# A change to a kernel

A Trainium2 kernel in Tile for eight cores. Each change is traced through the code before it is run; then its result is given, and at the end why.

## The inputs

From the reference program:

~~~python
kernel_name = 'mk_flamingo_gated_d1_seqx_r8_b4b61e'
~~~

The reference program's inputs, by name, type and shape, before any split over the cores:

~~~text
x: bfloat16 [16, 128, 128]
ctx_2048: bfloat16 [16, 128, 256]
mask_BxS2_fk1: bfloat16 [16, 128]
g_xattn: bfloat16 [1]
g_ffn: bfloat16 [1]
L0_xattn_W_src: bfloat16 [256, 256]
L0_xattn_b_src: bfloat16 [256]
L0_xattn_W_tgt: bfloat16 [128, 128]
L0_xattn_b_tgt: bfloat16 [128]
L0_xattn_W_out: bfloat16 [128, 256]
L0_xattn_b_out: bfloat16 [128]
L0_ffn_w1: bfloat16 [8, 352, 128]
L0_ffn_w2: bfloat16 [8, 128, 352]
L0_ffn_w3: bfloat16 [8, 352, 128]
L0_ffn_new_w1: bfloat16 [1, 352, 128]
L0_ffn_new_w2: bfloat16 [1, 128, 352]
L0_ffn_new_w3: bfloat16 [1, 352, 128]
L0_ffn_gate_weight: bfloat16 [8, 128]
L0_ffn_new_gate_weight: bfloat16 [1, 128]
L0_ffn_gate_bias: bfloat16 [1]
~~~

## The kernel

This version passes the check below.

~~~python
import concourse.bass as bass
import concourse.tile as tile
from concourse import mybir
BF = mybir.dt.bfloat16
F32 = mybir.dt.float32
F32R = mybir.dt.float32r
ALU = mybir.AluOpType
ACTF = mybir.ActivationFunctionType
AX = mybir.AxisListType
NEG = -1.0e30
def input_shard_spec():
    s = ("core_a", "core_b", "hbm")
    return {
        "x": (s, None, None),
        "ctx_2048": (s, None, None),
        "mask_BxS2_fk1": (s, None),
    }
class InOrder:
    def __init__(self, tc, eng):
        self.tc, self.eng = tc, eng
    def __getattr__(self, name):
        f = getattr(self.eng, name)
        def call(*a, **k):
            ins = f(*a, **k)
            self.tc.keep_in_program_order(ins)
            return ins
        return call
def kernel(tc, ins, outs):
    nc = tc.nc
    out = outs[0][:]
    ins = {k: v[tuple(slice(None) for _ in v.shape)] for k, v in ins.items()}
    NE, HID = 9, 352
    HO = (0, 128, HID - 128)
    POOL, SP = nc.gpsimd, nc.sync
    PE, DVE, ACT = InOrder(tc, nc.tensor), InOrder(tc, nc.vector), InOrder(tc, nc.scalar)
    BS = [slice(0, 128), slice(128, 256)]
    with (
        tc.sbuf_pool(name="c", bufs=1) as cp,
        tc.sbuf_pool(name="hs", bufs=8) as hp,
        tc.psum_pool(name="px", bufs=1) as px,
        tc.psum_pool(name="ps", bufs=2) as pp,
        nc.allow_non_contiguous_dma(reason="small"),
    ):
        T = lambda shape, dt, name: cp.tile(shape, dt, name=name)
        P = lambda shape, dt, name: pp.tile(shape, dt, name=name, tag="b")
        two = lambda shape, dt, name: [T(shape, dt, f"{name}{b}") for b in range(2)]
        ACT.preload_act_table_set('natural_log_exp_and_others')
        x_sb = T([128, 2, 128], BF, "x_sb")
        SP.dma_start(out=x_sb[:], in_=ins["x"].rearrange("b t d -> t b d"))
        Ws = T([128, 2, 256], BF, "Ws")
        nc.scalar.dma_start(out=Ws[:], in_=ins["L0_xattn_W_src"].rearrange("(c o) f -> o c f", c=2))
        cn = T([128, 2, 256], BF, "cn")
        SP.dma_start(out=cn[:], in_=ins["ctx_2048"].rearrange("b s f -> s b f"))
        mrow = T([128, 256], BF, "mrow")
        nc.scalar.dma_start(out=mrow[:], in_=ins["mask_BxS2_fk1"].rearrange("b s -> (b s)").partition_broadcast(128))
        Wt = T([128, 128], BF, "Wt")
        SP.dma_start(out=Wt[:], in_=ins["L0_xattn_W_tgt"])
        gg = two([128, 1], BF, "gg")
        for k, nm in enumerate(("g_xattn", "g_ffn")):
            nc.scalar.dma_start(out=gg[k][:], in_=ins[nm].partition_broadcast(128))
        Wo = T([128, 256], BF, "Wo")
        nc.scalar.dma_start(out=Wo[:], in_=ins["L0_xattn_W_out"])
        w1T = T([128, 8, HID], BF, "w1T")
        w3T = T([128, 8, HID], BF, "w3T")
        w2T = T([128, 3, 8, 128], BF, "w2T")
        for wT, nm in ((w1T, "L0_ffn_w1"), (w3T, "L0_ffn_w3")):
            SP.dma_start_transpose(out=wT[:].rearrange("p e h -> p (e h)").unsqueeze(1),
                                   in_=ins[nm].rearrange("e h d -> (e h) d"))
        w2f = ins["L0_ffn_w2"].rearrange("e d h -> (e d) h")
        SP.dma_start_transpose(out=w2T[:, 0:2].rearrange("p c e d -> p c (e d)"), in_=w2f[:, 0:256])
        SP.dma_start_transpose(out=w2T[:, 2:3].rearrange("p c e d -> p c (e d)"), in_=w2f[:, HO[2]:HID])
        rows = T([1, 512], BF, "rows")
        gb = T([1, 16], BF, "gb")
        bmask = T([128, 8], F32, "bmask")
        ident = T([128, 128], BF, "ident")
        gates = T([16, 128], BF, "gates")
        POOL.memset(ident[:], 1.0)
        POOL.affine_select(out=ident[:], in_=ident[:], pattern=[[1, 128]], base=0,
                           channel_multiplier=-1, compare_op=ALU.is_equal, fill=0.0)
        POOL.dma_start(out=rows[:, 256:384], in_=ins["L0_xattn_b_tgt"].unsqueeze(0))
        POOL.dma_start(out=rows[:, 0:256], in_=ins["L0_xattn_b_src"].unsqueeze(0))
        POOL.memset(bmask[:], 1.0)
        POOL.affine_select(out=bmask[:], in_=bmask[:], pattern=[[-16, 8]], base=0,
                           channel_multiplier=1, compare_op=ALU.is_ge, fill=0.0)
        POOL.affine_select(out=bmask[:], in_=bmask[:], pattern=[[16, 8]], base=15,
                           channel_multiplier=-1, compare_op=ALU.is_ge, fill=0.0)
        POOL.dma_start(out=rows[:, 384:512], in_=ins["L0_xattn_b_out"].unsqueeze(0))
        DVE.memset(gates[:], 0.0)
        POOL.dma_start(out=gates[0:8, :], in_=ins["L0_ffn_gate_weight"])
        POOL.dma_start(out=gates[8:9, :], in_=ins["L0_ffn_new_gate_weight"])
        DVE.memset(gb[:], 0.0)
        POOL.dma_start(out=gb[:, 8:9], in_=ins["L0_ffn_gate_bias"].unsqueeze(0))
        nat = {}
        for nm in ("w1", "w3"):
            nat[nm] = T([128, 3, 128], BF, "n" + nm)
            src = ins["L0_ffn_new_" + nm].rearrange("e h d -> (e h) d")
            POOL.dma_start(out=nat[nm][:, 0:2, :], in_=src[0:256].rearrange("(c p) d -> p c d", c=2))
            POOL.dma_start(out=nat[nm][:, 2, :], in_=src[HO[2]:HID])
        nat["w2"] = T([128, HID], BF, "nw2")
        POOL.dma_start(out=nat["w2"][:], in_=ins["L0_ffn_new_w2"].rearrange("e d h -> (e d) h"))
        POOL.memset(w2T[0:32, 2, :, :], 0.0)
        warm = T([128, 512], BF, "warm")
        DVE.memset(warm[:], 0.0)
        onesp = T([128, 128], BF, "onesp")
        DVE.memset(onesp[:], 1.0)
        ones = onesp[0:1, :]
        onesf = T([1, 128], F32, "onesf")
        DVE.memset(onesf[:], 1.0)
        ebase = T([128, 2], F32, "ebase")
        DVE.memset(ebase[:], 0.36787944117144233)
        mhalf = T([128, 1], F32, "mhalf")
        DVE.memset(mhalf[:], -0.5)
        epsc = T([128, 1], F32, "epsc")
        DVE.memset(epsc[:], 1e-5)
        vaug = two([128, 8, 17], BF, "vaug")
        DVE.memset(vaug[0][:], 1.0)
        DVE.memset(vaug[1][:], 1.0)
        identf = T([128, 128], F32, "identf")
        DVE.tensor_copy(identf[:], ident[:])
        negrow = T([128, 256], BF, "negrow")
        negcol = T([128, 2], F32, "negcol")
        mcolf = T([128, 2], F32, "mcolf")
        emask = T([128, 2], F32, "emask")
        tg = two([128, 1], F32, "tg")
        xn = two([128, 128], F32, "xn")
        xnT = two([128, 128], F32, "xnT")
        qT = two([128, 128], F32R, "qT")
        K2 = two([128, 2, 128], F32R, "K2")
        negmax = two([128, 8], BF, "negmax")
        pT = two([128, 8, 128], BF, "pT")
        uT = two([128, 128], F32, "uT")
        cw = two([128, NE], F32, "cw")
        x1nT = two([128, 128], BF, "x1nT")
        x1nTf = two([128, 128], F32, "x1nTf")
        gateT = T([128, 16], F32, "gateT")
        WsT = T([128, 2, 256], BF, "WsT")
        ctxT = two([128, 256], BF, "ctxT")
        WtT = T([128, 128], F32, "WtT")
        WoT = T([128, 2, 128], F32, "WoT")
        bo = T([1, 128], F32, "bo")
        newT = {}
        att = [px.tile([128, 512], F32, name=f"att{j}") for j in range(4)]
        x1w = [px.tile([128, 512], F32, name=f"x1_{b}") for b in range(2)]
        x1 = [t[:, 0:128] for t in x1w]
        def spin(n, w=512):
            for _ in range(n):
                PE.matmul(x1w[1][:, 0:w], warm[:, 0:128], warm[:, 0:w], start=True, stop=True)
        mvs = {}
        def ln1_stats(b):
            st = T([128, 6], F32, f"st{b}")
            DVE.bn_stats(st[:], x_sb[:, b, :])
            mv = T([128, 2], F32, f"mv{b}")
            DVE.bn_aggr(mv[:], st[:])
            rs = T([128, 1], F32, f"rs{b}")
            ACT.activation(rs[:], mv[:, 1:2], ACTF.Ln, bias=epsc[:])
            ACT.activation(rs[:], rs[:], ACTF.Exp, scale=-0.5)
            mvs[b] = (mv, rs)
        def ln1_apply(b):
            mv, rs = mvs[b]
            DVE.tensor_scalar(xn[b][:], x_sb[:, b, :], mv[:, 0:1], rs[:], ALU.subtract, ALU.mult)
        def xnt(b):
            xps = P([128, 128], F32, "xps")
            PE.transpose(xps[:], xn[b][:], identf[:])
            DVE.tensor_copy(xnT[b][:], xps[:])
        def qproj(b):
            qps = P([128, 128], F32, "qps")
            PE.matmul(qps[:], rows[:, 256:384], ones, start=True, stop=False)
            PE.matmul(qps[:], WtT[:], xnT[b][:], start=False, stop=True)
            DVE.tensor_tensor(qT[b][:], qps[:], mrow[:, BS[b]], ALU.mult)
        def mask_row(b, j):
            PE.matmul(att[j][:, 0:256].rearrange("p (a s) -> p a s", a=2), onesp[32 * j:32 * j + 1, :],
                      negrow[32 * j:32 * j + 1, BS[b]].unsqueeze(1).to_broadcast([1, 2, 128]),
                      start=True, stop=False, skip_group_check=True)
        def raw(b, j):
            r = slice(32 * j, 32 * j + 32)
            PE.matmul(att[j][:, 0:256].rearrange("p (a s) -> p a s", a=2), qT[b][r, :], K2[b][r, :, :],
                      start=False, stop=True, skip_group_check=True)
            for a in range(2):
                PE.matmul(att[j][:, 256 + a * 128:384 + a * 128], K2[b][r, a, :], qT[b][r, :],
                          start=False, stop=False, skip_group_check=True)
        def rowmax(b, j):
            DVE.tensor_reduce(negmax[b][:, 2 * j:2 * j + 2], att[j][:, 0:256].rearrange("p (a s) -> p a s", a=2),
                              AX.X, ALU.max, negate=True)
        def sub_exp(b, j):
            for a in range(2):
                h = 2 * j + a
                PE.matmul(att[j][:, 256 + a * 128:384 + a * 128],
                          negmax[b][:, h:h + 1].to_broadcast([128, 128]), ident[:],
                          start=False, stop=True, skip_group_check=True)
            ACT.activation(pT[b][:, 2 * j:2 * j + 2, :].rearrange("p a t -> p (a t)"),
                           att[j][:, 256:512], ACTF.Exp, bias=negcol[:, b:b + 1], scale=0.25)
        avs = {}
        def weigh(b, j):
            if j == 0:
                avs[b] = P([128, 8, 17], F32, "av")
            for h in (2 * j, 2 * j + 1):
                PE.matmul(avs[b][:, h, :], pT[b][:, h, :], vaug[b][:, h, :], start=True, stop=True)
        def resid(b):
            PE.matmul(x1[b], ident[:], x_sb[:, b, :], start=True, stop=False, skip_group_check=True)
            PE.matmul(x1[b], onesf[:], bo[:], start=False, stop=False, skip_group_check=True)
            PE.matmul(x1[b], xnT[b][:], WoT[:, 0, :], start=False, stop=False, skip_group_check=True)
        upd = two([128, 8, 16], F32, "upd")
        def normalize(b):
            rz = T([128, 8], F32, f"rz{b}")
            DVE.reciprocal(rz[:], avs[b][:, :, 16])
            DVE.tensor_tensor(upd[b][:], avs[b][:, :, 0:16], rz[:].unsqueeze(2).to_broadcast([128, 8, 16]), ALU.mult)
        def upd_turn(b):
            ups = P([128, 128], F32, "ups")
            PE.transpose(ups[:], upd[b][:].rearrange("p h j -> p (h j)"), identf[:])
            DVE.tensor_copy(uT[b][:], ups[:])
        def upd_out(b):
            PE.matmul(x1[b], uT[b][:], WoT[:, 1, :], start=False, stop=True, skip_group_check=True)
        def ln2_stats(b):
            st = T([128, 6], F32, f"st2{b}")
            DVE.bn_stats(st[:], x1[b])
            mv = T([128, 2], F32, f"mv2{b}")
            DVE.bn_aggr(mv[:], st[:])
            ve = T([128, 1], F32, f"ve{b}")
            DVE.tensor_scalar(ve[:], mv[:, 1:2], 1e-5, None, ALU.add)
            rs = T([128, 1], F32, f"rs2{b}")
            POOL.tensor_tensor(rs[:], ve[:], mhalf[:], ALU.pow)
            mvs[b] = (mv, rs)
        def ln2_apply(b):
            mv, rs = mvs[b]
            x1n = T([128, 128], F32, f"x1n{b}")
            DVE.tensor_scalar(x1n[:], x1[b], mv[:, 0:1], rs[:], ALU.subtract, ALU.mult)
            nps = P([128, 128], F32, "nps")
            PE.transpose(nps[:], x1n[:], identf[:])
            DVE.tensor_copy(x1nT[b][:], nps[:])
            ACT.activation(x1nTf[b][:], nps[:], ACTF.Copy)
        def route(b):
            lps = P([128, 16], F32, "lps")
            PE.matmul(lps[:, 0:NE], ones, gb[:, 0:NE], start=True, stop=False)
            PE.matmul(lps[:, 0:NE], x1nTf[b][:], gateT[:, 0:NE], start=False, stop=True)
            yield
            lg = T([128, NE], F32, f"lg{b}")
            DVE.tensor_copy(lg[:], lps[:, 0:NE])
            m8 = T([128, 8], F32, f"m8{b}")
            DVE.max(m8[:], lg[:])
            en = T([128, 2], F32, f"en{b}")
            pw = POOL.tensor_tensor(en[:], ebase[:], m8[:, 0:2], ALU.pow)
            if b == 1:
                tc.hold_ready_signals([list(range(8))], behind=pw.ins)
            yield
            i12 = T([128, 2, NE], F32, f"i12{b}")
            for k in range(2):
                DVE.tensor_scalar(i12[:, k, :], lg[:], m8[:, k:k + 1], None, ALU.is_ge)
            yield
            a = T([128, 3], F32, f"a{b}")
            DVE.tensor_scalar(a[:, 0:2], en[:], 1.0, 3.0e35, ALU.add, ALU.min)
            yield
            t = T([128, 1], F32, f"t{b}")
            DVE.scalar_tensor_tensor(t[:], a[:, 0:1], 1e-20, a[:, 1:2], ALU.mult, ALU.mult)
            DVE.tensor_tensor(a[:, 2:3], a[:, 1:2], a[:, 0:1], ALU.subtract)
            yield
            den = T([128, 1], F32, f"den{b}")
            DVE.scalar_tensor_tensor(den[:], a[:, 0:1], a[:, 1:2], t[:], ALU.add, ALU.add)
            yield
            r = T([128, 1], F32, f"r{b}")
            DVE.reciprocal(r[:], den[:])
            yield
            wk = T([128, 3], F32, f"wk{b}")
            DVE.tensor_scalar(wk[:], a[:], r[:], tg[1][:], ALU.mult, ALU.mult)
            yield
            DVE.tensor_scalar(i12[:, 1, :], i12[:, 1, :], wk[:, 0:1], None, ALU.mult)
            yield
            DVE.scalar_tensor_tensor(cw[b][:], i12[:, 0, :], wk[:, 2:3], i12[:, 1, :], ALU.mult, ALU.add)
            ready.add(b)
        ready = set()
        def new_weight(nm):
            nps = P([128, 3, 128], BF, "n" + nm + "p")
            for c in range(3):
                src = nat[nm][:, c, :] if nm != "w2" else nat[nm][:, HO[c]:HO[c] + 128]
                PE.transpose(nps[:, c, :], src, ident[:])
            newT[nm] = T([128, 3, 128], BF, "T" + nm)
            ACT.activation(newT[nm][:], nps[:], ACTF.Copy)
            if nm == "w2":
                POOL.memset(newT["w2"][0:32, 2, :], 0.0)
        live = {}
        def hidden(i):
            b, e = divmod(i, NE)
            h1, h3 = (att[2 * (i % 2) + k][:, 0:384].rearrange("p (c t) -> p c t", c=3) for k in range(2))
            for wT, nm, hps in ((w1T, "w1", h1), (w3T, "w3", h3)):
                for c in range(3):
                    w = wT[:, e, HO[c]:HO[c] + 128] if e < 8 else newT[nm][:, c, :]
                    PE.matmul(hps[:, c, :], w, x1nT[b][:], start=True, stop=True)
            live[i] = (h1, h3)
        def gate(i):
            h1, h3 = live[i]
            sl = hp.tile([128, 3, 128], BF, name="sl")
            ACT.activation(sl[:], h1, ACTF.Silu)
            H = hp.tile([128, 3, 128], BF, name="H")
            DVE.tensor_tensor(H[:], sl[:], h3, ALU.mult)
            live[i] = H
        def down(i):
            b, e = divmod(i, NE)
            H = live.pop(i)
            y = P([128, 128], F32, "y")
            for c in range(3):
                w = w2T[:, c, e, :] if e < 8 else newT["w2"][:, c, :]
                PE.matmul(y[:], H[:, c, :], w, start=(c == 0), stop=(c == 2))
            ys = hp.tile([128, 128], BF, name="ys")
            ACT.activation(ys[:], y[:], ACTF.Copy, scale=cw[b][:, e:e + 1])
            live[i] = ys
        def acc(i):
            b, e = divmod(i, NE)
            PE.matmul(x1[b], ident[:], live.pop(i)[:], start=False, stop=True, skip_group_check=True)
        def turn(ps, src):
            tp = ps.bitcast(BF)[:, 0:512].rearrange("p (c s) -> p c s", c=2)
            for c in range(2):
                for r in range(2):
                    PE.transpose(tp[:, c, r * 128:(r + 1) * 128], src[:, r, c * 128:(c + 1) * 128], ident[:])
            return tp
        def keys(b):
            for a in range(2):
                DVE.scalar_tensor_tensor(K2[b][:, a, :], kps[:, BS[b]], emask[:, a:a + 1], mrow[:, BS[b]],
                                         ALU.mult, ALU.mult)
        def tanh(k):
            ACT.activation(tg[k][:], gg[k][:], ACTF.Exp, scale=2.0)
            yield
            DVE.tensor_scalar(tg[k][:], tg[k][:], 1.0, None, ALU.add)
            yield
            DVE.reciprocal(tg[k][:], tg[k][:])
            yield
            DVE.tensor_scalar(tg[k][:], tg[k][:], -2.0, 1.0, ALU.mult, ALU.add)
            yield
        spin(5)
        ln1_stats(0)
        ln1_stats(1)
        ln1_apply(0)
        tp = turn(att[0][:], Ws)
        ACT.activation(WsT[:], tp, ACTF.Copy)
        wps = att[2][:].bitcast(BF)[:, 0:128]
        PE.transpose(wps, Wt[:], ident[:])
        ACT.activation(WtT[:], wps, ACTF.Copy)
        DVE.tensor_scalar(negrow[:], mrow[:], 0.0, NEG, ALU.is_equal, ALU.mult)
        xnt(0)
        tp = turn(att[1][:], cn)
        ACT.activation(ctxT[0][:], tp[:, 0, :], ACTF.Copy)
        DVE.tensor_copy(ctxT[1][:], tp[:, 1, :])
        mps = x1w[0][:, 0:2]
        for b in range(2):
            PE.matmul(mps[:, b:b + 1], mrow[0:1, BS[b]], ones[:, 0:1], start=True, stop=True)
        spin(1)
        qproj(0)
        kpt = P([128, 256], F32, "kps")
        kps = kpt[:]
        PE.matmul(kps, rows[:, 0:128], ones[:, 0:1].to_broadcast([1, 256]), start=True, stop=False)
        for c in range(2):
            PE.matmul(kps, WsT[:, c, 0:128], ctxT[c][:], start=False, stop=(c == 1))
        DVE.tensor_reduce(emask[:], bmask[:].rearrange("p (j a) -> p a j", a=2), AX.X, ALU.add)
        for j in range(4):
            mask_row(0, j)
        keys(0)
        vps = P([128, 2, 128], F32, "vps")
        for b in range(2):
            PE.matmul(vps[:, b, :], ones, rows[:, 128:256], start=True, stop=False)
            for c in range(2):
                PE.matmul(vps[:, b, :], ctxT[c][:, BS[b]], WsT[:, c, 128:256], start=False, stop=(c == 1))
        t0 = tanh(0)
        next(t0)
        DVE.tensor_copy(mcolf[:], mps)
        next(t0)
        for b in range(2):
            ACT.activation(vaug[b][:, :, 0:16], vps[:, b, :].rearrange("p (h j) -> p h j", h=8),
                           ACTF.Copy, scale=mcolf[:, b:b + 1])
        for j in range(4):
            raw(0, j)
        DVE.tensor_scalar(negcol[:], mcolf[:], 0.0, NEG, ALU.is_equal, ALU.mult)
        next(t0)
        ln1_apply(1)
        next(t0)
        rowmax(0, 0)
        wo_ps = x1w[0][:, 128:256].bitcast(BF).rearrange("p (c o) -> p c o", c=2)
        for c in range(2):
            PE.transpose(wo_ps[:, c, :], Wo[:, c * 128:(c + 1) * 128], ident[:])
        ACT.activation(WoT[:], wo_ps, ACTF.Copy, scale=tg[0][:])
        rowmax(0, 1)
        sub_exp(0, 0)
        keys(1)
        xnt(1)
        rowmax(0, 2)
        sub_exp(0, 1)
        rowmax(0, 3)
        sub_exp(0, 2)
        DVE.tensor_scalar(bo[:], rows[:, 384:512], tg[0][0:1, :], None, ALU.mult)
        qproj(1)
        sub_exp(0, 3)
        resid(0)
        for j in range(4):
            weigh(0, j)
        normalize(0)
        for j in range(4):
            mask_row(1, j)
        for j in range(4):
            raw(1, j)
        rowmax(1, 0)
        upd_turn(0)
        sub_exp(1, 0)
        rowmax(1, 1)
        upd_out(0)
        sub_exp(1, 1)
        rowmax(1, 2)
        ln2_stats(0)
        rowmax(1, 3)
        sub_exp(1, 2)
        sub_exp(1, 3)
        t1 = tanh(1)
        next(t1)
        ACT.preload_act_table_set('silu_and_others')
        resid(1)
        ln2_apply(0)
        for j in range(4):
            weigh(1, j)
        normalize(1)
        upd_turn(1)
        gps = P([128, 16], BF, "gps")
        PE.transpose(gps[:], gates[:], ident[0:16, 0:16])
        DVE.tensor_copy(gateT[:], gps[:])
        yo = two([128, 128], BF, "yo")
        N = 2 * NE
        def side():
            upd_out(1)
            next(t1)
            r0 = route(0)
            next(r0)
            next(t1)
            next(r0)
            yield
            ln2_stats(1)
            next(t1)
            next(r0)
            yield
            next(r0)
            next(r0)
            yield
            for _ in r0:
                yield
                next(r0, None)
            ln2_apply(1)
            yield
            r1 = route(1)
            next(r1)
            next(r1)
            yield
            next(r1)
            for _ in r1:
                yield
                next(r1, None)
        sd = side()
        pend, accs = [], []
        hidden(0)
        for i in range(N + 8):
            if i + 1 < N:
                hidden(i + 1)
            if i < N:
                gate(i)
            next(sd, None)
            if i in (4, 5, 6):
                new_weight(("w1", "w3", "w2")[i - 4])
            for _ in range(2 if len(pend) > 1 else 1):
                if pend and pend[0] // NE in ready:
                    k = pend.pop(0)
                    down(k)
                    accs.append(k)
            if i < N:
                pend.append(i)
            while len(accs) > (1 if i < N else 0):
                k = accs.pop(0)
                acc(k)
                if k == NE - 1:
                    DVE.tensor_copy(yo[0][:], x1[0])
            if not pend and not accs and i >= N:
                break
        DVE.tensor_copy(yo[1][:], x1[1])
        every = T([128, 8, 2, 128], BF, "every")
        with tc.collective(replica_groups=[list(range(8))], shared_outs=[every[:]], sems=1) as cc:
            (recv,) = cc.sems
            inc = 0
            for b in range(2):
                inc += cc.remote_dma_broadcast_einops(every[:, :, b, :], yo[b][:], remote_sem=recv,
                                                      repeat="R p f -> S p R f")
            cc.wait_inc(recv, inc, acquire=[every[:]])
        SP.dma_start(out=out.rearrange("(r b) t d -> t (r b) d", b=2),
                     in_=every[:].rearrange("p r b d -> p (r b) d"))
~~~

## The check

Each version is built for the chip and then run in the instruction-level simulator with its race detector on. The run must end, and the outputs must be finite and agree with the reference within bounds. A version can fail by a data race, a semaphore race, a deadlock, NaN or inf, wrong values, a read of memory that it has not written, or a refusal by the build. The simulator fills memory that was never written with NaN and refuses most reads of bytes that still belong to an earlier tile. Tile gives a tile its slot at its first write; tiles of one tag take their slots in the order in which the code first writes them, while other ready work may be reordered; a deadlock over slots is found when the kernel is built.

## Change 1, to the kernel above

~~~diff
--- before.py
+++ after.py
@@ -271,9 +271,9 @@
             nps = P([128, 3, 128], BF, "n" + nm + "p")
             for c in range(3):
                 src = nat[nm][:, c, :] if nm != "w2" else nat[nm][:, HO[c]:HO[c] + 128]
-                PE.transpose(nps[:, c, :], src, ident[:])
+                nc.tensor.transpose(nps[:, c, :], src, ident[:])
             newT[nm] = T([128, 3, 128], BF, "T" + nm)
-            ACT.activation(newT[nm][:], nps[:], ACTF.Copy)
+            nc.scalar.activation(newT[nm][:], nps[:], ACTF.Copy)
             if nm == "w2":
                 POOL.memset(newT["w2"][0:32, 2, :], 0.0)
         live = {}
@@ -283,14 +283,14 @@
             for wT, nm, hps in ((w1T, "w1", h1), (w3T, "w3", h3)):
                 for c in range(3):
                     w = wT[:, e, HO[c]:HO[c] + 128] if e < 8 else newT[nm][:, c, :]
-                    PE.matmul(hps[:, c, :], w, x1nT[b][:], start=True, stop=True)
+                    nc.tensor.matmul(hps[:, c, :], w, x1nT[b][:], start=True, stop=True)
             live[i] = (h1, h3)
         def gate(i):
             h1, h3 = live[i]
             sl = hp.tile([128, 3, 128], BF, name="sl")
-            ACT.activation(sl[:], h1, ACTF.Silu)
+            nc.scalar.activation(sl[:], h1, ACTF.Silu)
             H = hp.tile([128, 3, 128], BF, name="H")
-            DVE.tensor_tensor(H[:], sl[:], h3, ALU.mult)
+            nc.vector.tensor_tensor(H[:], sl[:], h3, ALU.mult)
             live[i] = H
         def down(i):
             b, e = divmod(i, NE)
@@ -298,13 +298,13 @@
             y = P([128, 128], F32, "y")
             for c in range(3):
                 w = w2T[:, c, e, :] if e < 8 else newT["w2"][:, c, :]
-                PE.matmul(y[:], H[:, c, :], w, start=(c == 0), stop=(c == 2))
+                nc.tensor.matmul(y[:], H[:, c, :], w, start=(c == 0), stop=(c == 2))
             ys = hp.tile([128, 128], BF, name="ys")
-            ACT.activation(ys[:], y[:], ACTF.Copy, scale=cw[b][:, e:e + 1])
+            nc.scalar.activation(ys[:], y[:], ACTF.Copy, scale=cw[b][:, e:e + 1])
             live[i] = ys
         def acc(i):
             b, e = divmod(i, NE)
-            PE.matmul(x1[b], ident[:], live.pop(i)[:], start=False, stop=True, skip_group_check=True)
+            nc.tensor.matmul(x1[b], ident[:], live.pop(i)[:], start=False, stop=True, skip_group_check=True)
         def turn(ps, src):
             tp = ps.bitcast(BF)[:, 0:512].rearrange("p (c s) -> p c s", c=2)
             for c in range(2):
@@ -447,39 +447,35 @@
             for _ in r1:
                 yield
                 next(r1, None)
-        sd = side()
-        pend, accs = [], []
-        hidden(0)
-        for i in range(N + 8):
-            if i + 1 < N:
-                hidden(i + 1)
-            if i < N:
-                gate(i)
-            next(sd, None)
-            if i in (4, 5, 6):
-                new_weight(("w1", "w3", "w2")[i - 4])
-            for _ in range(2 if len(pend) > 1 else 1):
-                if pend and pend[0] // NE in ready:
-                    k = pend.pop(0)
-                    down(k)
-                    accs.append(k)
-            if i < N:
-                pend.append(i)
-            while len(accs) > (1 if i < N else 0):
-                k = accs.pop(0)
-                acc(k)
-                if k == NE - 1:
-                    DVE.tensor_copy(yo[0][:], x1[0])
-            if not pend and not accs and i >= N:
-                break
-        DVE.tensor_copy(yo[1][:], x1[1])
-        every = T([128, 8, 2, 128], BF, "every")
-        with tc.collective(replica_groups=[list(range(8))], shared_outs=[every[:]], sems=1) as cc:
-            (recv,) = cc.sems
-            inc = 0
-            for b in range(2):
-                inc += cc.remote_dma_broadcast_einops(every[:, :, b, :], yo[b][:], remote_sem=recv,
-                                                      repeat="R p f -> S p R f")
-            cc.wait_inc(recv, inc, acquire=[every[:]])
-        SP.dma_start(out=out.rearrange("(r b) t d -> t (r b) d", b=2),
-                     in_=every[:].rearrange("p r b d -> p (r b) d"))
+        n_sem = 2
+        evs = [T([128, 8, 128], BF, f"every{b}") for b in range(2)]
+        with tc.collective(replica_groups=[list(range(8))], shared_outs=[e[:] for e in evs], sems=2) as cc:
+            def send(b):
+                nc.vector.tensor_copy(yo[b][:], x1[b])
+                inc = cc.remote_dma_broadcast_einops(evs[b][:], yo[b][:], remote_sem=cc.sems[b],
+                                                     repeat="R p f -> S p R f")
+                cc.wait_inc(cc.sems[b], inc, acquire=[evs[b][:]])
+                SP.dma_start(out=out.rearrange("(r b) t d -> b t r d", b=2)[b], in_=evs[b][:])
+            sd = side()
+            hidden(0)
+            lag = 3
+            for i in range(N + 2):
+                if i + 1 < N:
+                    hidden(i + 1)
+                if i < N:
+                    gate(i)
+                next(sd, None)
+                if i in (4, 5, 6):
+                    new_weight(("w1", "w3", "w2")[i - 4])
+                if i == NE + 2:
+                    for k in range(NE):
+                        pass
+                if 1 <= i <= N:
+                    down(i - 1)
+                if i >= 2:
+                    acc(i - 2)
+                    if i - 2 == NE - 1:
+                        send(0)
+            for _ in sd:
+                pass
+            send(1)
~~~

### Trace

1. The hunks, in order.
- `new_weight`: its `PE.transpose` and `ACT.activation` become plain `nc.tensor` / `nc.scalar` calls. It uses PSUM tag "b" tiles and `newT`.
- `hidden`, `gate`: plain engines on `att[0..3]`, `sl`, `H`.
- `down`, `acc`: plain engines on `y` (tag "b"), `ys`, `cw[b]`, `x1[b]`.
- Loop: `pend`, `accs` and the `ready` test go. In their place are `if 1 <= i <= N: down(i - 1)` and `if i >= 2: acc(i - 2)`, over `range(N + 2)`.
- Output: `every` [128,8,2,128] becomes `evs[0..1]`, each [128,8,128]. The collective gets `sems=2`, and its block now encloses the loop. `send(b)` copies, broadcasts, waits and stores per half.
- `n_sem`, `lag` and the `pass` loop touch nothing.

2. Dropping `InOrder` removes only `keep_in_program_order`. Tile still derives the read-after-write, write-after-read and write-after-write edges from the traced order of accesses. Is any ordering here carried by queue position alone? `acc` adds to `x1[b]` with `start=False`, a sum whose order does not matter. Each `hidden` group is a single `start=True, stop=True` matmul. Such a `start` clears the `has_written` bits of the whole bank, but the Trainium skill (PSUM page) says that only bits are cleared, not data, and none of those three groups accumulates again. In `down`, the three matmuls write the same `y`, so they keep their traced order. This point closes on tile dependencies.

3. Bank reuse in `hidden`: trip i traces `hidden(i+1)` on pair (i+1)%2, which is the pair of i-1. `gate(i-1)` was traced in trip i-1 and reads both of those banks. The new writes follow those reads by write-after-read edges, so nothing is lost here.

4. The removed gate is the larger question. The old loop let an expert down only under `pend[0] // NE in ready`, and `ready.add(b)` runs after the write of `cw[b]`. The new loop calls `down(i - 1)` unconditionally. In which trip is `cw[0]` traced as written? The advances of `route(0)`, by its yields:
- yield 1 after the `lps` matmuls, 2 after `pow`, 3 after `is_ge`, 4 after `ALU.min`, 5 after the subtract, 6 after `den`, 7 after the reciprocal, 8 after `wk`, 9 after the `i12` product. Then comes the `cw[b][:]` write.
- i=0: `side` runs `next(r0)` twice, reaching yield 2.
- i=1: `ln2_stats(1)`, one `next(r0)`, reaching yield 3.
- i=2: two advances, reaching yield 5.
- i=3: `for _ in r0` reaches yield 6, then `side` yields.
- i=4: `next(r0, None)` reaches 7, and the for reaches 8.
- i=5: `next` reaches 9, and the for runs to the end. `cw[0]` is written here, followed by `ln2_apply(1)`.

5. Where is `cw[0]` first read? At i=1, `next(sd, None)` brings the route to yield 3, then `down(0)` traces `ACT.activation(ys[:], y[:], ACTF.Copy, scale=cw[b][:, e:e + 1])`, now on `nc.scalar`, with b=0, e=0. Nothing earlier writes `cw`: `cw = two([128, NE], F32, "cw")` only makes the tiles, and no memset covers them. At i=2, 3 and 4, `down(1)`, `down(2)` and `down(3)` read columns 1, 2 and 3. `down(4)` at i=5 comes after `next(sd, None)` and is the first to follow the write.

6. Could reordering put the write first? Dependencies follow the traced order: for those four reads there is no prior write to wait on, and the later `scalar_tensor_tensor` into `cw[0]` is ordered after them as write-after-read. The write is therefore held behind the bad reads on every schedule. Moreover, the tile gets its slot at its first write, so the read comes before the tile has memory at all. The bytes are unwritten or belong to something else. This is a certain fault, not a race.

7. The same test for `cw[1]`. At i=6 `route(1)` reaches yield 2; i=7 reaches 4; i=8 reaches 6; i=9 reaches 8; i=10 reaches 9 and then the end, which writes `cw[1]`. `down(9)` is traced at i=10 after `next(sd, None)`, so the second half just makes it.

8. Other first reads. `newT["w1"]` and `newT["w3"]` are made at i=4 and 5 and used by `hidden(8)` at i=7. `newT["w2"]` is made at i=6 and used by `down(8)` at i=9. `x1nT[1]` is written at i=5 and used by `hidden(9)` at i=8. `acc(0)` at i=2 follows `ln2_apply(0)`, which came before the loop. `acc(9)` at i=11 follows `ln2_apply(1)`. All of these are in order.

9. Output part. `acc(8)` falls at i=10 and `send(0)` follows it; the last `acc(17)` falls at i=19, before `send(1)`. Each half has its own semaphore and its own `evs[b]`, and the store reads `evs[b]` after `wait_inc` with `acquire`. `out` viewed as "b t r d" at [b] is [t, r, d], matching [128,8,128]. `hold_ready_signals` at i=6 is now called inside the collective block; how the builder treats that is not printed, and nothing is rested on it.

10. Weighing: the certain fault is the four reads of `cw[0]` in trips 1 to 4, ahead of its only write in trip 5. It would be met as a read of memory never written. Should the fill be read instead, NaN would pass through `ys` into `x1[0]`; a slot complaint at build is a smaller possibility, since the tile has no slot at the read. The forecast is a failure by an unwritten read.

Verdict before the run: it reads memory that it has not written, or goes out of bounds (chance of passing: 3 in 100).

### Result

The version read memory that it had not written, or went out of bounds.

~~~text
concourse.bass_interp.WorkerFailure: Worker process crashed during simulation: 1 (exit code 1), 2 (exit code 1), 3 (exit code 1), 4 (exit code 1), 5 (exit code 1), 6 (exit code 1), 7 (exit code 1), 8 (exit code 1)
Worker 1 raised RuntimeError: Attempt to read data for sbuf tensor cw0_195 (id: 54) accessed memory that's uninitialized
(The other workers' errors are in this exception's `raised`, and on stderr.)
~~~

## Trying a fix

Step 5 found it: worker 1's uninitialized `cw0_195` is `cw[0]`, read by `down(0)` in trip 1, before step 4's write in trip 5. The repair must trace every `down` after its route's final write, so the unused `lag` becomes a real lag of 5.

~~~diff
--- before.py
+++ after.py
@@ -459,6 +459,6 @@
             sd = side()
             hidden(0)
-            lag = 3
-            for i in range(N + 2):
+            lag = 5
+            for i in range(N + lag + 1):
                 if i + 1 < N:
                     hidden(i + 1)
@@ -471,9 +471,9 @@
                     for k in range(NE):
                         pass
-                if 1 <= i <= N:
-                    down(i - 1)
-                if i >= 2:
-                    acc(i - 2)
-                    if i - 2 == NE - 1:
+                if lag <= i < N + lag:
+                    down(i - lag)
+                if i > lag:
+                    acc(i - lag - 1)
+                    if i - lag - 1 == NE - 1:
                         send(0)
             for _ in sd:
~~~

`down(0)` now follows the `cw[0]` write in trip 5, and `down(9)` in trip 14 follows the `cw[1]` write in trip 10. At most six `H` tiles await use, against eight slots. The last `acc(17)` comes in trip 23, the last of `range(24)`. The build already accepted the collective around the loop; a race in its early entry or sends, hidden by the first stop, is the remaining risk. Chance of passing: 84 in 100.

The patched version passed the check.

The pass confirms that the lag of 5 cures the fault: the `cw` reads now find written columns (the patched version was not run on a chip). It gives up the downs' place one trip behind `gate`, and `send(0)` moves from trip 10 to trip 14. With one lag for a whole half, the first half needs five trips, because `down(0)` must wait for trip 5; the second, with `cw[1]` written in trip 10, needed only one. The race feared in the forecast did not appear.

## Why change 1 failed

The deciding rule is Tile's: a dependency follows the traced order, so a read traced before any write has no producer to wait for, and the later write is ordered after it. In the passing kernel, `if pend and pend[0] // NE in ready:` protected these lines, because `ready.add(b)` follows the `cw[b]` write.

By the code, a chip would be harmed too: the scale would be whatever SBUF held, and wrong values would be added into `x1[0]`. That was not run.

The trace in hindsight. The forecast was right and the cause was the real one. Steps 4 and 5 decided it, and their yield counts recount correctly.

Step 6: "the read comes before the tile has memory at all" is false. The build finished and the simulator resolved the read to a placed SBUF tensor, whose bytes were merely uninitialized. Step 10's smaller possibility of a slot complaint at build did not occur.

Step 9 left `hold_ready_signals` inside the collective block open. The failing version was built with that call there, so the build accepts it, and the patched version passed the check with the call in the same place. Step 7's finding for `cw[1]` recounts correctly.

To carry over. When a loop drops a readiness test such as `pend[0] // NE in ready`, count the generator's yields against the trips and check that each tile's write is traced before its first read.
